# A change to a kernel

A Trainium2 kernel in Tile. Each change is traced through the code before it is run; then its result is given, and at the end why.

## The inputs

From the reference program:

~~~python
kernel_name = 'mk_adj_resnorm_d2_adj_512_bfedf4'
def setup_inputs(seed: int = 0):
    np.random.seed(seed)
    _w = jnp.asarray
    def _rec_inputs():
        import jax
        import jax.numpy as jnp
        _gk = jax.random.key(seed)
        x = -0.0003929 + 0.9999 * jax.random.normal(jax.random.fold_in(_gk, 1), (64, 256, 512), jnp.float32)
        _a = jax.random.bernoulli(jax.random.fold_in(_gk, 2), 0.125, (64, 256, 256))
        _a = jnp.logical_or(_a, jnp.swapaxes(_a, -1, -2))
        _a = jnp.logical_or(_a, jnp.eye(256, dtype=bool))
        _af = _a.astype(jnp.float32)
        _af = _af * jax.random.uniform(jax.random.fold_in(_gk, 3), (64, 256, 256), jnp.float32, 0.05, 1)
        adj = _af
        _nm = jnp.ones((64, 256), dtype=bool)
        nodemask = jnp.where(_nm, 1.0, 0.0).astype(jnp.float32)
        return x, adj, nodemask
    x, adj, nodemask = _rec_inputs()
    def _L0_gnn_setup():
        import jax, jax.numpy as jnp
        import numpy as np
        EPS = 1e-06
        key = jax.random.key(seed)
        k1, k2, k3 = jax.random.split(key, 3)
        B, N, F, O = (8, 4096, 512, 512)
        x = jax.random.normal(k1, (B, N, F), dtype=jnp.float32)
        adj = jax.random.uniform(k2, (B, N, N), dtype=jnp.float32)
        W = jax.random.normal(k3, (O, 2 * F), dtype=jnp.float32) * (1.0 / np.sqrt(2 * F))
        return {'x': x, 'adj': adj, 'W': W}
    _L0_gnn_all = _L0_gnn_setup()
    _L0_gnn_in = {k: v for k, v in _L0_gnn_all.items() if k in ('W', )}
    del _L0_gnn_all
    def _L1_gnn_setup():
        import jax, jax.numpy as jnp
        import numpy as np
        B, N, IN_DIM, ATT_DIM = (2, 8192, 512, 512)
        key = jax.random.key(seed)
        k1, k2, k3, k4 = jax.random.split(key, 4)
        X = jax.random.normal(k1, (B, N, IN_DIM), dtype=jnp.float32)
        adj = jax.random.uniform(k2, (B, N, N), dtype=jnp.float32)
        mask = jnp.ones((B, N), dtype=jnp.float32)
        Wqk = jax.random.normal(k3, (IN_DIM, 2 * ATT_DIM), dtype=jnp.float32) / np.sqrt(IN_DIM)
        Wv = jax.random.normal(k4, (IN_DIM, IN_DIM), dtype=jnp.float32) / np.sqrt(IN_DIM)
        return {'X': X, 'adj': adj, 'mask': mask, 'Wqk': Wqk, 'Wv': Wv}
    _L1_gnn_all = _L1_gnn_setup()
    _L1_gnn_in = {k: v for k, v in _L1_gnn_all.items() if k in ('Wqk', 'Wv', )}
    del _L1_gnn_all
    return {
        "x": x,
        "adj": adj,
        "nodemask": nodemask,
        "L0_gnn_W": _L0_gnn_in["W"],
        "L1_gnn_Wqk": _L1_gnn_in["Wqk"],
        "L1_gnn_Wv": _L1_gnn_in["Wv"],
    }
~~~

## The kernel

This version passes the check below.

~~~python
from contextlib import ExitStack
import concourse.bass as bass
import concourse.tile as tile
from concourse import mybir
from concourse._compat import with_exitstack
from concourse.masks import make_identity
F32 = mybir.dt.float32
AF = mybir.ActivationFunctionType
OP = mybir.AluOpType
AX = mybir.AxisListType
P = 128
G = 4
DEG_EPS = 1e-6
LN_EPS = 1e-5
@with_exitstack
def resnorm_kernel(
    ctx: ExitStack,
    tc: tile.TileContext,
    x: bass.AP,
    x_t: bass.AP,
    adj: bass.AP,
    adj_t: bass.AP,
    mask_t: bass.AP,
    w_t: bass.AP,
    wqk_t: bass.AP,
    wv: bass.AP,
    out: bass.AP,
):
    nc = tc.nc
    B, N, F = x.shape
    A = wqk_t.shape[0] // 2
    NT, NF, NA = N // P, F // P, A // P
    inv_scale = 1.0 / float(A) ** 0.5
    const = ctx.enter_context(tc.tile_pool(name="const", bufs=1))
    pool = ctx.enter_context(tc.tile_pool(name="pool", bufs=2))
    small = ctx.enter_context(tc.tile_pool(name="small", bufs=4))
    ps_mm = ctx.enter_context(tc.tile_pool(name="ps_mm", bufs=6, space=bass.MemoryType.PSUM))
    ps_tp = ctx.enter_context(tc.tile_pool(name="ps_tp", bufs=2, space=bass.MemoryType.PSUM))
    xs, adjs, rows, xTs, adjms, rdegs, x1s, x1Ts, scores, probs = ({} for _ in range(10))
    def load(g):
        xTs[g] = pool.tile([P, NF, N], F32, name="xT", bufs=3)
        nc.sync.dma_start(xTs[g], x_t[g].rearrange("(c p) n -> p c n", p=P))
        adjs[g] = pool.tile([P, NT, N], F32, name="adj", bufs=4)
        nc.sync.dma_start(adjs[g], adj_t[g].rearrange("(t p) i -> p t i", p=P))
        rows[g] = pool.tile([P, NT, N], F32, name="rows", bufs=3)
        nc.sync.dma_start(rows[g], adj[g].rearrange("(t p) j -> p t j", p=P))
        xs[g] = pool.tile([P, NT, F], F32, name="x", bufs=3)
        nc.sync.dma_start(xs[g], x[g].rearrange("(t p) f -> p t f", p=P))
    load(0)
    w_sb = const.tile([P, 2 * NF, F], F32, name="w_sb")
    for h in (1, 0):
        nc.scalar.dma_start(
            w_sb[:, h * NF:(h + 1) * NF, :],
            w_t[h * F:(h + 1) * F, :].rearrange("(c p) o -> p c o", p=P),
        )
    mask_sb = const.tile([P, NT, B], F32, name="mask_sb")
    nc.sync.dma_start(mask_sb, mask_t)
    load(1)
    wv_sb = const.tile([P, NF, F], F32, name="wv_sb")
    nc.gpsimd.dma_start(wv_sb, wv.rearrange("(c p) o -> p c o", p=P))
    ident = const.tile([P, P], F32, name="ident")
    make_identity(nc, ident)
    eps = const.tile([P, 1], F32, name="eps")
    nc.vector.memset(eps, LN_EPS)
    m_sb = const.tile([P, NF, F], F32, name="m_sb")
    def make_m():
        wqk = const.tile([P, 2 * NA, F], F32, name="wqk")
        nc.scalar.dma_start(wqk, wqk_t.rearrange("(a p) f -> p a f", p=P))
        for c in range(NF):
            ps = ps_mm.tile([P, F], F32, name="mm")
            for a in range(NA):
                nc.tensor.matmul(ps, wqk[:, a, c * P:(c + 1) * P], wqk[:, NA + a, :],
                                 start=(a == 0), stop=(a == NA - 1))
            nc.scalar.copy(m_sb[:, c, :], ps)
    def transpose_rows(src, dst):
        for t in range(NT):
            ps = ps_tp.tile([P, NF, P], F32, name="tp")
            for c in range(NF):
                nc.tensor.transpose(ps[:, c, :], src[:, t, c * P:(c + 1) * P], ident)
            nc.scalar.copy(dst[:, :, t * P:(t + 1) * P], ps)
    def project(xT, t, w, c0=0):
        ps = ps_mm.tile([P, F], F32, name="mm")
        for c in range(NF):
            nc.tensor.matmul(ps, xT[:, c, t * P:(t + 1) * P], w[:, c0 + c, :], start=(c == 0), stop=(c == NF - 1))
        return ps
    def aggregate(a, rows, t):
        ps = ps_mm.tile([P, F], F32, name="mm")
        for j in range(NT):
            nc.tensor.matmul(ps, a[:, j, t * P:(t + 1) * P], rows[:, j, :],
                             start=(j == 0), stop=(j == NT - 1))
        return ps
    def layer_norm(src, dst):
        mv = small.tile([P, NT, 2], F32, name="mv")
        for t in range(NT):
            st = small.tile([P, 6], F32, name="st")
            nc.vector.bn_stats(st, src[:, t, :])
            nc.vector.bn_aggr(mv[:, t, :], st)
        rstd = small.tile([P, NT], F32, name="rstd")
        nc.scalar.activation(rstd, mv[:, :, 1], AF.Sqrt, bias=eps)
        nc.vector.reciprocal(rstd, rstd)
        for t in range(NT):
            nc.vector.tensor_scalar(dst[:, t, :], src[:, t, :], mv[:, t, 0:1], rstd[:, t:t + 1],
                                    op0=OP.subtract, op1=OP.mult)
    def prepare(g):
        deg = small.tile([P, NT], F32, name="deg")
        r = rows.pop(g)
        for t in range(NT):
            nc.scalar.activation(r[:, t, :], r[:, t, :], AF.Copy, accum_out=deg[:, t:t + 1])
        rdegs[g] = small.tile([P, NT], F32, name="rdeg")
        nc.vector.tensor_scalar(rdegs[g], deg, DEG_EPS, None, op0=OP.max)
        nc.vector.reciprocal(rdegs[g], rdegs[g])
        adjms[g] = pool.tile([P, NT, N], F32, name="adjm", bufs=3)
        for j in range(NT):
            nc.gpsimd.tensor_scalar(adjms[g][:, j, :], adjs[g][:, j, :], mask_sb[:, j, g:g + 1], None,
                                    op0=OP.mult)
    def layer0(g):
        xT = xTs.pop(g)
        y = pool.tile([P, NT, F], F32, name="y")
        for t in range(NT):
            nc.scalar.copy(y[:, t, :], project(xT, t, w_sb, NF))
        own = pool.tile([P, NT, F], F32, name="own")
        for t in range(NT):
            nc.scalar.copy(own[:, t, :], project(xT, t, w_sb))
        adj, rdeg, xg = adjs.pop(g), rdegs.pop(g), xs.pop(g)
        for t in range(NT):
            z = aggregate(adj, y, t)
            nc.vector.scalar_tensor_tensor(own[:, t, :], z, rdeg[:, t:t + 1], own[:, t, :],
                                           op0=OP.mult, op1=OP.add)
            nc.vector.scalar_tensor_tensor(own[:, t, :], own[:, t, :], 0.0, xg[:, t, :],
                                           op0=OP.max, op1=OP.add)
        x1s[g] = pool.tile([P, NT, F], F32, name="x1", bufs=G + 3)
        layer_norm(own, x1s[g])
    def score(g):
        if g % G == 0:
            scores[g // G] = small.tile([P, NT, G], F32, name="scores", bufs=2)
        w = scores[g // G]
        x1 = x1s[g]
        agg = pool.tile([P, NT, F], F32, name="agg")
        adjm = adjms.pop(g)
        for t in range(NT):
            nc.scalar.copy(agg[:, t, :], aggregate(adjm, x1, t))
        x1Ts[g] = pool.tile([P, NF, N], F32, name="x1T", bufs=G + 2)
        transpose_rows(x1, x1Ts[g])
        for t in range(NT):
            q = project(x1Ts[g], t, m_sb)
            nc.vector.scalar_tensor_tensor(agg[:, t, :], q, 1.0, agg[:, t, :], op0=OP.mult, op1=OP.mult,
                                           accum_out=w[:, t, g % G:g % G + 1])
    def softmax_rows(k):
        w = scores.pop(k)
        nc.vector.scalar_tensor_tensor(w, w, inv_scale, mask_sb[:, :, k * G:(k + 1) * G],
                                       op0=OP.mult, op1=OP.mult)
        wr = ps_tp.tile([G, NT, P], F32, name="tp")
        for t in range(NT):
            nc.tensor.transpose(wr[:, t, :], w[:, t, :], ident)
        top = small.tile([G, 1], F32, name="top")
        nc.vector.reduce_max(top, wr.rearrange("g t p -> g (t p)"), axis=AX.X)
        nc.vector.tensor_scalar(top, top, -1.0, None, op0=OP.mult)
        e = small.tile([G, NT, P], F32, name="e", bufs=2)
        total = small.tile([G, 1], F32, name="total")
        nc.scalar.activation(e, wr, AF.Exp, bias=top, accum_out=total)
        nc.vector.reciprocal(total, total)
        nc.vector.tensor_scalar(e, e, total, None, op0=OP.mult)
        return e
    def softmax_cols(k, e):
        ps = ps_tp.tile([P, NT, G], F32, name="tp")
        for t in range(NT):
            nc.tensor.transpose(ps[:, t, :], e[:, t, :], ident[:G, :G])
        probs[k] = small.tile([P, NT, G], F32, name="probs", bufs=2)
        nc.vector.tensor_copy(probs[k], ps)
    def finish(g):
        x1, x1T, p = x1s.pop(g), x1Ts.pop(g), probs[g // G]
        o = pool.tile([P, NT, F], F32, name="o", bufs=3)
        for t in range(NT):
            v = project(x1T, t, wv_sb)
            nc.vector.scalar_tensor_tensor(o[:, t, :], v, p[:, t, g % G:g % G + 1], x1[:, t, :],
                                           op0=OP.mult, op1=OP.add)
        layer_norm(o, o)
        nc.gpsimd.dma_start(out[g].rearrange("(t p) f -> p t f", p=P), o)
    prepare(0)
    for i in range(B + G + 1):
        if i + 2 < B:
            load(i + 2)
        if i + 1 < B:
            prepare(i + 1)
        if i < B:
            layer0(i)
        if i == 0:
            make_m()
        k, at = divmod(i - G - 1, G)
        e = softmax_rows(k) if at == 0 and 0 <= k < B // G else None
        if 0 <= i - 1 < B:
            score(i - 1)
        if e is not None:
            softmax_cols(k, e)
        if 0 <= i - 1 - G < B:
            finish(i - 1 - G)
def kernel(x, adj, nodemask, L0_gnn_W, L1_gnn_Wqk, L1_gnn_Wv):
    import numpy as np
    import concourse.bacc as bacc
    from concourse.bass_utils import run_bass_kernel_spmd
    B, N, F = x.shape
    nc = bacc.Bacc("TRN2", target_bir_lowering=False, num_devices=1)
    given = {
        "x": np.ascontiguousarray(x),
        "x_t": np.ascontiguousarray(np.transpose(x, (0, 2, 1))),
        "adj": np.ascontiguousarray(adj),
        "adj_t": np.ascontiguousarray(np.transpose(adj, (0, 2, 1))),
        "mask_t": np.ascontiguousarray(np.transpose(np.reshape(nodemask, (B, N // P, P)), (2, 1, 0))),
        "w_t": np.ascontiguousarray(np.transpose(L0_gnn_W)),
        "wqk_t": np.ascontiguousarray(np.transpose(L1_gnn_Wqk)),
        "wv": np.ascontiguousarray(L1_gnn_Wv),
    }
    args = [nc.dram_tensor(n, a.shape, mybir.dt.from_np(a.dtype), kind="ExternalInput").ap()
            for n, a in given.items()]
    args.append(nc.dram_tensor("out", (B, N, F), F32, kind="ExternalOutput").ap())
    with tile.TileContext(nc) as tc:
        resnorm_kernel(tc, *args)
    r = run_bass_kernel_spmd(nc, [given], core_ids=[0])
    return r.results[0]["out"]
~~~

## The check

Each version is built for the chip and then run in the instruction-level simulator with its race detector on. The run must end, and the outputs must be finite and agree with the reference within bounds. A version can fail by a data race, a semaphore race, a deadlock, NaN or inf, wrong values, a read of memory that it has not written, or a refusal by the build. The simulator fills memory that was never written with NaN and refuses most reads of bytes that still belong to an earlier tile. Tile gives a tile its slot at its first write; tiles of one tag take their slots in the order in which the code first writes them, while other ready work may be reordered; a deadlock over slots is found when the kernel is built.

## Change 1, to the kernel above

~~~diff
--- before.py
+++ after.py
@@ -1,3 +1,4 @@
+from collections import deque
 from contextlib import ExitStack
 import concourse.bass as bass
 import concourse.tile as tile
@@ -5,13 +6,15 @@
 from concourse._compat import with_exitstack
 from concourse.masks import make_identity
 F32 = mybir.dt.float32
+BF16 = mybir.dt.bfloat16
 AF = mybir.ActivationFunctionType
 OP = mybir.AluOpType
 AX = mybir.AxisListType
 P = 128
-G = 4
+Q = 32
 DEG_EPS = 1e-6
 LN_EPS = 1e-5
+A11, A12, S1, S2, S3, S4, A21, A22 = range(8)
 @with_exitstack
 def resnorm_kernel(
     ctx: ExitStack,
@@ -30,182 +33,532 @@
     B, N, F = x.shape
     A = wqk_t.shape[0] // 2
     NT, NF, NA = N // P, F // P, A // P
+    H, HF = NF // 2, F // 2
+    NP = B // 2
+    assert NT == 2 and NF == 4 and B % 2 == 0
     inv_scale = 1.0 / float(A) ** 0.5
+    nc.scalar.preload_act_table_set("natural_log_exp_and_others")
     const = ctx.enter_context(tc.tile_pool(name="const", bufs=1))
-    pool = ctx.enter_context(tc.tile_pool(name="pool", bufs=2))
+    pool = ctx.enter_context(tc.tile_pool(name="pool", bufs=1))
     small = ctx.enter_context(tc.tile_pool(name="small", bufs=4))
-    ps_mm = ctx.enter_context(tc.tile_pool(name="ps_mm", bufs=6, space=bass.MemoryType.PSUM))
-    ps_tp = ctx.enter_context(tc.tile_pool(name="ps_tp", bufs=2, space=bass.MemoryType.PSUM))
-    xs, adjs, rows, xTs, adjms, rdegs, x1s, x1Ts, scores, probs = ({} for _ in range(10))
-    def load(g):
-        xTs[g] = pool.tile([P, NF, N], F32, name="xT", bufs=3)
-        nc.sync.dma_start(xTs[g], x_t[g].rearrange("(c p) n -> p c n", p=P))
-        adjs[g] = pool.tile([P, NT, N], F32, name="adj", bufs=4)
-        nc.sync.dma_start(adjs[g], adj_t[g].rearrange("(t p) i -> p t i", p=P))
-        rows[g] = pool.tile([P, NT, N], F32, name="rows", bufs=3)
-        nc.sync.dma_start(rows[g], adj[g].rearrange("(t p) j -> p t j", p=P))
-        xs[g] = pool.tile([P, NT, F], F32, name="x", bufs=3)
-        nc.sync.dma_start(xs[g], x[g].rearrange("(t p) f -> p t f", p=P))
-    load(0)
-    w_sb = const.tile([P, 2 * NF, F], F32, name="w_sb")
-    for h in (1, 0):
-        nc.scalar.dma_start(
-            w_sb[:, h * NF:(h + 1) * NF, :],
-            w_t[h * F:(h + 1) * F, :].rearrange("(c p) o -> p c o", p=P),
-        )
-    mask_sb = const.tile([P, NT, B], F32, name="mask_sb")
-    nc.sync.dma_start(mask_sb, mask_t)
-    load(1)
-    wv_sb = const.tile([P, NF, F], F32, name="wv_sb")
-    nc.gpsimd.dma_start(wv_sb, wv.rearrange("(c p) o -> p c o", p=P))
+    psum = ctx.enter_context(tc.tile_pool(name="psum", bufs=1, space=bass.MemoryType.PSUM))
+    dram = ctx.enter_context(tc.tile_pool(name="dram", bufs=2, space=bass.MemoryType.DRAM))
+    banks = [psum.tile([P, 2, F], F32, name=f"bank{k}") for k in range(4)]
+    (adjs, rows, xs, Xs, inner0, rdegs, sumsA, sumsM, owns, ys, zs, aggs, vs, x1Ts, inner1, scores, columns,
+     rows_w, probs) = ({} for _ in range(19))
+    late_work, spare = deque(), [0.0]
+    def tick(us):
+        spare[0] = min(spare[0] + us, 1.5)
+        while late_work and spare[0] > 0.0:
+            cost, work = late_work.popleft()
+            spare[0] -= cost
+            work()
+    def soon(us=0.7):
+        spare[0] -= us
+    def run(order, **units):
+        for name in order.split():
+            units[name].pop(0)()
+    queued = [None]
+    def mm(ps, a, b, start=False):
+        i = nc.tensor.matmul(ps, a, b, start=start, stop=True, skip_group_check=True)
+        tc.keep_in_program_order(i)
+        queued[0] = i.ins
+    def first(out, in_):
+        return tc.keep_in_program_order(nc.sync.dma_start(out, in_))
+    dma = [first]
+    def load_adj(j):
+        adjs[j] = pool.tile([P, 2, NT, N], F32, name="adj", bufs=2)
+        for k in range(2):
+            dma[0](adjs[j][:, k], adj_t[2 * j + k].rearrange("(t p) i -> p t i", p=P))
+    def load_rows(j):
+        rows[j] = pool.tile([P, 2, NT, N], F32, name="rows")
+        for k in range(2):
+            dma[0](rows[j][:, k], adj[2 * j + k].rearrange("(t p) j -> p t j", p=P))
+    def load_x(j):
+        xs[j] = pool.tile([P, 2, NT, F], F32, name="x")
+        for k in range(2):
+            dma[0](xs[j][:, k], x[2 * j + k].rearrange("(t p) f -> p t f", p=P))
+    def tiles_of(X, k, t):
+        return X[:, k, (A11 if t == 0 else A21):(A12 if t == 0 else A22) + 1].rearrange(
+            "p h e n -> p (h e) n")
+    def load_xT(j):
+        Xs[j] = pool.tile([P, 2, 8, H, P], F32, name="xT")
+        for k in range(2):
+            src = x_t[2 * j + k].rearrange("(c p) (t n) -> t p c n", p=P, t=NT)
+            for t in range(NT):
+                dma[0](tiles_of(Xs[j], k, t), src[t])
+    w0 = const.tile([P, 2 * NF, F], F32, name="w0")
+    w1 = const.tile([P, 2 * NF, F], F32, name="w1")
+    setup = ExitStack()
+    sp = setup.enter_context(tc.tile_pool(name="setup", bufs=1))
+    wqk = sp.tile([P, 2 * NA, F], F32, name="wqk")
+    for a in range(NA):
+        src = wqk_t.rearrange("(h a p) f -> a p h f", p=P, h=2)[a]
+        first(wqk.rearrange("p (h a) f -> a p h f", h=2)[a], src)
+    w0_of = w_t.rearrange("(k h p) o -> k p h o", p=P, h=H)
+    for k in (0, 2):
+        first(w0[:, k * H:(k + 1) * H, :], w0_of[k])
+    load_xT(0)
+    for k in (3, 1):
+        first(w0[:, k * H:(k + 1) * H, :], w0_of[k])
+    load_adj(0)
+    load_rows(0)
+    load_x(0)
+    mask_sb = const.tile([P, B, NT], F32, name="mask_sb")
+    first(mask_sb, mask_t)
+    first(w1[:, NF:, :], wv.rearrange("(c p) o -> p c o", p=P))
+    dma[0] = nc.sync.dma_start
     ident = const.tile([P, P], F32, name="ident")
     make_identity(nc, ident)
     eps = const.tile([P, 1], F32, name="eps")
     nc.vector.memset(eps, LN_EPS)
-    m_sb = const.tile([P, NF, F], F32, name="m_sb")
-    def make_m():
-        wqk = const.tile([P, 2 * NA, F], F32, name="wqk")
-        nc.scalar.dma_start(wqk, wqk_t.rearrange("(a p) f -> p a f", p=P))
-        for c in range(NF):
-            ps = ps_mm.tile([P, F], F32, name="mm")
-            for a in range(NA):
-                nc.tensor.matmul(ps, wqk[:, a, c * P:(c + 1) * P], wqk[:, NA + a, :],
-                                 start=(a == 0), stop=(a == NA - 1))
-            nc.scalar.copy(m_sb[:, c, :], ps)
-    def transpose_rows(src, dst):
+    wide = [const.tile([P, Q], F32, name=f"wide{k}") for k in (0, 1)]
+    for w in wide:
+        nc.vector.memset(w, 0.0)
+    ones = const.tile([1, P], BF16, name="ones")
+    nc.vector.memset(ones, 1.0)
+    def fill(pair):
+        for k in range(2):
+            mm(pair[:, k].rearrange("p (a n) -> p a n", n=P), ones,
+               ones[:, None, :].to_broadcast([1, F // P, P]), start=True)
+    for pair in banks:
+        fill(pair)
+    def weight_product(c, ps):
+        def unit(a):
+            def go():
+                mm(ps, wqk[:, a, c * P:(c + 1) * P], wqk[:, NA + a, :], start=(a == 0))
+                if a == NA - 1:
+                    nc.scalar.copy(w1[:, c, :], ps)
+                tick(0.85)
+            return go
+        return [unit(a) for a in range(NA)]
+    def weight_sums(w, name):
+        b11, b21, b12, b22 = (w[:, k * H:(k + 1) * H, :] for k in range(4))
+        t1, t2, t4 = (const.tile([P, H, F], F32, name=f"{name}{k}") for k in (1, 2, 4))
+        it = const.tile([P, 3, 3, HF], F32, name=f"{name}i")
+        sides = {"B22": b22, "T2": t2, "T3": b12, "T4": t4}
+        nc.vector.tensor_sub(t1, b12, b11)
+        nc.vector.tensor_sub(t2, b22, t1)
+        nc.vector.tensor_sub(b12, b22, b12)
+        nc.vector.tensor_sub(t4, b21, t2)
+        both = w[:, :NF, :].rearrange("p (h e) f -> p h e f", h=2)
+        for b, k in ((both, slice(0, 2)), (t1[:, None], slice(2, 3))):
+            c11, c12, c21, c22 = (b[:, :, e, h * HF:(h + 1) * HF] for e in range(2) for h in range(2))
+            i1, i2, i4 = (it[:, r, k] for r in range(3))
+            nc.vector.tensor_sub(i1, c12, c11)
+            nc.vector.tensor_sub(i2, c22, i1)
+            nc.vector.tensor_sub(c12, c22, c12)
+            nc.vector.tensor_sub(i4, c21, i2)
+        for n, (p, b) in enumerate((("P1", b11), ("P2", b21), ("P5", t1))):
+            sides[p] = {"B11": b[:, 0, :HF], "B21": b[:, 1, :HF], "B22": b[:, 1, HF:], "T3": b[:, 0, HF:],
+                        "T1": it[:, 0, n], "T2": it[:, 1, n], "T4": it[:, 2, n]}
+        return sides
+    def outer_sums(X, eng, ks=slice(0, 2)):
+        a = lambda s: X[:, ks, s]
+        eng.tensor_add(a(S1), a(A21), a(A22))
+        eng.tensor_sub(a(S2), a(S1), a(A11))
+        eng.tensor_sub(a(S3), a(A11), a(A21))
+        eng.tensor_sub(a(S4), a(A12), a(S2))
+    def inner_sums(X, name, eng):
+        i = pool.tile([P, 4, 3, P], F32, name=name)
+        a11, a12, a21, a22 = (X[:, k, A11:S1 + 1, e] for k in range(2) for e in range(2))
+        eng.tensor_add(i[:, 0], a21, a22)
+        eng.tensor_sub(i[:, 1], i[:, 0], a11)
+        eng.tensor_sub(i[:, 2], a11, a21)
+        eng.tensor_sub(i[:, 3], a12, i[:, 1])
+        return i
+    def adj_sums(j):
+        a, s = adjs[j], pool.tile([P, 4, 2, P], F32, name="sa", bufs=2)
+        a11, a21, a12, a22 = (a[:, :, t, h * P:(h + 1) * P] for t in range(2) for h in range(2))
+        nc.gpsimd.tensor_add(s[:, 0], a21, a22)
+        nc.gpsimd.tensor_sub(s[:, 1], s[:, 0], a11)
+        nc.gpsimd.tensor_sub(s[:, 2], a11, a21)
+        nc.gpsimd.tensor_sub(s[:, 3], a12, s[:, 1])
+        return {"A11": a11, "A12": a12, "A22": a22, "S1": s[:, 0], "S2": s[:, 1], "S3": s[:, 2], "S4": s[:, 3]}
+    def mask_adj(j):
+        for k in range(2):
+            for t in range(NT):
+                nc.scalar.activation(adjs[j][:, k, t], adjs[j][:, k, t], AF.Copy,
+                                     scale=mask_sb[:, 2 * j + k, t:t + 1])
+    def degrees(j):
+        deg = small.tile([P, 2, NT], F32, name="deg")
+        r = rows.pop(j)
+        for k in range(2):
+            for t in range(NT):
+                nc.scalar.activation(r[:, k, t], r[:, k, t], AF.Copy, accum_out=deg[:, k, t:t + 1])
+        rdegs[j] = small.tile([P, 2, NT], F32, name="rdeg")
+        nc.vector.tensor_scalar(rdegs[j], deg, DEG_EPS, None, op0=OP.max)
+        nc.vector.reciprocal(rdegs[j], rdegs[j])
+    def inner(p, n, X, I, sides, w, q, done=None):
+        b = sides[p]
+        s = lambda r: I[:, r, n]
+        lo, hi = w[:, :HF], w[:, HF:]
+        fifth = small.tile([P, HF], F32, name="fifth", bufs=2)
+        def first_two():
+            mm(hi, s(0), b["T1"], start=True)
+            mm(lo, X[:, 0, n, 0], b["B11"])
+            nc.scalar.copy(q[:, 0, :HF], lo)
+            tick(0.85)
+        def second():
+            mm(lo, s(1), b["T2"])
+            nc.scalar.copy(q[:, 0, HF:], lo)
+            tick(0.43)
+        def third():
+            mm(lo, s(2), b["T3"])
+            nc.scalar.copy(q[:, 1].rearrange("p (h f) -> p h f", h=2),
+                           lo[:, None, :].to_broadcast([P, 2, HF]))
+            nc.scalar.copy(fifth, hi)
+            mm(q[:, 0, :HF], X[:, 0, n, 1], b["B21"])
+            tick(0.85)
+        def last_two():
+            mm(q[:, 1, :HF], X[:, 1, n, 1], b["T4"])
+            mm(q[:, 0, HF:], s(3), b["B22"])
+            nc.vector.tensor_add(q[:, :, HF:], q[:, :, HF:], fifth[:, None, :].to_broadcast([P, 2, HF]))
+            soon()
+            if done:
+                done()
+            tick(0.85)
+        return [first_two, second, third, last_two]
+    def outer(ps, k, X, slot, b, done=None):
+        def unit(e):
+            def go():
+                mm(ps[:, k], X[:, k, slot, e], b[:, e])
+                if e == H - 1 and done:
+                    done(k)
+                tick(0.85)
+            return go
+        return [unit(e) for e in range(H)]
+    def sums_T(val):
+        b11, b12, b21, b22 = (val[:, :, t, h * HF:(h + 1) * HF] for t in range(NT) for h in range(2))
+        tv = pool.tile([P, 4, 2, HF], F32, name="tv")
+        t1, t2, t3, t4 = (tv[:, r] for r in range(4))
+        nc.vector.tensor_sub(t1, b12, b11)
+        nc.vector.tensor_sub(t2, b22, t1)
+        nc.vector.tensor_sub(t3, b22, b12)
+        nc.vector.tensor_sub(t4, b21, t2)
+        soon(4.0)
+        return {"B11": b11, "B21": b21, "B22": b22, "T1": t1, "T2": t2, "T3": t3, "T4": t4}
+    def gather(a, w, dst, u, p5, p2):
+        r11, r12, r21, r22 = (dst[:, :, t, h * HF:(h + 1) * HF] for t in range(NT) for h in range(2))
+        def twice(ps, s, b, start=True):
+            for k in range(2):
+                mm(ps[:, k * HF:(k + 1) * HF], a[s][:, k], w[b][:, k], start=start and k == 0)
+        def of(ps):
+            return ps.rearrange("p (k f) -> p k f", k=2)
+        def u1():
+            twice(u, "A11", "B11")
+            nc.scalar.copy(r11, of(u))
+            tick(0.85)
+        def g2():
+            twice(p2, "A12", "B21")
+            nc.vector.tensor_add(r11, of(p2), r11)
+            soon()
+            tick(0.85)
+        def g5():
+            twice(p5, "S1", "T1")
+            tick(0.85)
+        def u2():
+            twice(u, "S2", "T2", start=False)
+            nc.scalar.copy(r12, of(u))
+            tick(0.85)
+        def u3():
+            twice(u, "S3", "T3", start=False)
+            nc.scalar.copy(r22, of(u))
+            nc.vector.tensor_add(r22, of(p5), r22)
+            soon()
+            tick(0.85)
+        def g3():
+            twice(p5, "S4", "B22", start=False)
+            nc.vector.tensor_add(r12, of(p5), r12)
+            soon()
+            tick(0.85)
+        def u4():
+            twice(u, "A22", "T4", start=False)
+            nc.scalar.copy(r21, of(u))
+            tick(0.85)
+        return dict(a=[u1], b=[g2], c=[g5], d=[u2], e=[u3], f=[g3], g=[u4])
+    def layer_norm(src, mv, n):
+        def stats(t):
+            st = small.tile([P, 6], F32, name="st")
+            nc.vector.bn_stats(st, src[:, t])
+            nc.vector.bn_aggr(mv[:, t], st)
+        def scale():
+            rstd = small.tile([P, n], F32, name="rstd")
+            nc.scalar.activation(rstd, mv[:, :, 1], AF.Ln, bias=eps)
+            nc.scalar.activation(rstd, rstd, AF.Exp, scale=-0.5)
+            shift = small.tile([P, n], F32, name="shift")
+            nc.vector.scalar_tensor_tensor(shift, mv[:, :, 0], -1.0, rstd, op0=OP.mult, op1=OP.mult)
+            for t in range(n):
+                nc.scalar.activation(src[:, t], src[:, t], AF.Identity, bias=shift[:, t:t + 1],
+                                     scale=rstd[:, t:t + 1])
+        return [(0.8, lambda t=t: stats(t)) for t in range(n)], [(0.2, scale)]
+    def norm0(j):
+        own, z, rdeg = owns[j], zs.pop(j), rdegs.pop(j)
+        x1Ts[j] = pool.tile([P, 2, 8, H, P], F32, name="x1T")
+        work = []
+        def combine(k, t):
+            o = own[:, k, t]
+            nc.vector.scalar_tensor_tensor(o, z[:, k, t], rdeg[:, k, t:t + 1], o, op0=OP.mult, op1=OP.add)
+            nc.vector.scalar_tensor_tensor(o, o, 0.0, xs[j][:, k, t], op0=OP.max, op1=OP.add)
+        for k in range(2):
+            mv = small.tile([P, NT, 2], F32, name="mv")
+            stats, scale = layer_norm(own[:, k], mv, NT)
+            for t in range(NT):
+                work += [(1.5, lambda k=k, t=t: combine(k, t)), stats[t]]
+            work += scale
+        if j < NP - 1:
+            turns = [(1.4, lambda k=k: transpose_rows(own[:, k], x1Ts[j], k)) for k in range(2)]
+            work = work[:6] + turns[:1] + work[6:] + turns[1:]
+        late_work.extend(work)
+    def transpose_rows(src, X, k):
+        sq = pool.tile([P, P // Q, NF, NT, Q], F32, name="sq")
         for t in range(NT):
-            ps = ps_tp.tile([P, NF, P], F32, name="tp")
+            nc.vector.transpose(sq[:, :, :, t, :].rearrange("p b c q -> p c b q"), src[:, t, :])
+        for a in range(P // Q):
+            for b in range(P // Q):
+                for t in range(NT):
+                    nc.sync.dma_start(tiles_of(X, k, t)[b * Q:(b + 1) * Q, :, a * Q:(a + 1) * Q],
+                                      sq[a * Q:(a + 1) * Q, b, :, t])
+    def scale_scores(j, to):
+        nc.vector.scalar_tensor_tensor(to, scores.pop(j), inv_scale, mask_sb[:, 2 * j:2 * j + 2, :],
+                                       op0=OP.mult, op1=OP.mult)
+    def send_scores(j):
+        w = columns[j] = wide[j % 2]
+        scale_scores(j, w[:, :2 * NT].rearrange("p (k t) -> p k t", k=2))
+        turned = small.tile([P, Q], F32, name="turned", bufs=2)
+        nc.vector.transpose(turned, w)
+        soon(0.4)
+        d = dram.tile([2 * NT, P], F32, name="d")
+        for a in range(P // Q):
+            nc.sync.dma_start(d[:, a * Q:(a + 1) * Q], turned[a * Q:a * Q + 2 * NT, :])
+        row = rows_w[j] = small.tile([P, 2, N], F32, name="row", bufs=1)
+        nc.sync.dma_start(row, d.rearrange("(k t) p -> k (t p)", k=2).partition_broadcast(P))
+    def softmax(j):
+        w, row = columns.pop(j), rows_w.pop(j)
+        top = small.tile([P, 2], F32, name="top")
+        nc.vector.reduce_max(top, row, axis=AX.X, negate=True)
+        total = small.tile([P, 2], F32, name="total")
+        p = probs[j] = small.tile([P, 2, NT], F32, name="probs", bufs=2)
+        for k in range(2):
+            nc.scalar.activation(row[:, k], row[:, k], AF.Exp, bias=top[:, k:k + 1],
+                                 accum_out=total[:, k:k + 1])
+            nc.scalar.activation(p[:, k], w[:, k * NT:(k + 1) * NT], AF.Exp, bias=top[:, k:k + 1])
+        nc.vector.reciprocal(total, total)
+        nc.vector.tensor_tensor(p, p, total[:, :, None].to_broadcast([P, 2, NT]), op=OP.mult)
+    def finish(j):
+        v, x1 = vs[j], owns.pop(j)
+        work = []
+        def add(k, t):
+            nc.vector.scalar_tensor_tensor(v[:, k, t], v[:, k, t], probs[j][:, k, t:t + 1], x1[:, k, t],
+                                           op0=OP.mult, op1=OP.add)
+        def store(k):
+            nc.sync.dma_start(out[2 * j + k].rearrange("(t p) f -> p t f", p=P), v[:, k])
+        for k in range(2):
+            mv = small.tile([P, NT, 2], F32, name="mv")
+            stats, scale = layer_norm(v[:, k], mv, NT)
+            for t in range(NT):
+                work += [(0.7, lambda k=k, t=t: add(k, t)), stats[t]]
+            work += scale + [(0.0, lambda k=k: store(k))]
+        late_work.extend(work)
+    def turn_last(X, x1, k, ps):
+        for t in range(NT):
             for c in range(NF):
-                nc.tensor.transpose(ps[:, c, :], src[:, t, c * P:(c + 1) * P], ident)
-            nc.scalar.copy(dst[:, :, t * P:(t + 1) * P], ps)
-    def project(xT, t, w, c0=0):
-        ps = ps_mm.tile([P, F], F32, name="mm")
-        for c in range(NF):
-            nc.tensor.matmul(ps, xT[:, c, t * P:(t + 1) * P], w[:, c0 + c, :], start=(c == 0), stop=(c == NF - 1))
-        return ps
-    def aggregate(a, rows, t):
-        ps = ps_mm.tile([P, F], F32, name="mm")
-        for j in range(NT):
-            nc.tensor.matmul(ps, a[:, j, t * P:(t + 1) * P], rows[:, j, :],
-                             start=(j == 0), stop=(j == NT - 1))
-        return ps
-    def layer_norm(src, dst):
-        mv = small.tile([P, NT, 2], F32, name="mv")
+                tc.keep_in_program_order(
+                    nc.tensor.transpose(ps[:, t, c * P:(c + 1) * P], x1[:, k, t, c * P:(c + 1) * P], ident))
+            copy = nc.scalar.copy if t else nc.vector.tensor_copy
+            copy(tiles_of(X, k, t), ps[:, t].rearrange("p (c n) -> p c n", c=NF))
+    def softmax_last(j, k, w, ps):
+        wr = ps[:1, 0, :N]
         for t in range(NT):
-            st = small.tile([P, 6], F32, name="st")
-            nc.vector.bn_stats(st, src[:, t, :])
-            nc.vector.bn_aggr(mv[:, t, :], st)
-        rstd = small.tile([P, NT], F32, name="rstd")
-        nc.scalar.activation(rstd, mv[:, :, 1], AF.Sqrt, bias=eps)
-        nc.vector.reciprocal(rstd, rstd)
-        for t in range(NT):
-            nc.vector.tensor_scalar(dst[:, t, :], src[:, t, :], mv[:, t, 0:1], rstd[:, t:t + 1],
-                                    op0=OP.subtract, op1=OP.mult)
-    def prepare(g):
-        deg = small.tile([P, NT], F32, name="deg")
-        r = rows.pop(g)
-        for t in range(NT):
-            nc.scalar.activation(r[:, t, :], r[:, t, :], AF.Copy, accum_out=deg[:, t:t + 1])
-        rdegs[g] = small.tile([P, NT], F32, name="rdeg")
-        nc.vector.tensor_scalar(rdegs[g], deg, DEG_EPS, None, op0=OP.max)
-        nc.vector.reciprocal(rdegs[g], rdegs[g])
-        adjms[g] = pool.tile([P, NT, N], F32, name="adjm", bufs=3)
-        for j in range(NT):
-            nc.gpsimd.tensor_scalar(adjms[g][:, j, :], adjs[g][:, j, :], mask_sb[:, j, g:g + 1], None,
-                                    op0=OP.mult)
-    def layer0(g):
-        xT = xTs.pop(g)
-        y = pool.tile([P, NT, F], F32, name="y")
-        for t in range(NT):
-            nc.scalar.copy(y[:, t, :], project(xT, t, w_sb, NF))
-        own = pool.tile([P, NT, F], F32, name="own")
-        for t in range(NT):
-            nc.scalar.copy(own[:, t, :], project(xT, t, w_sb))
-        adj, rdeg, xg = adjs.pop(g), rdegs.pop(g), xs.pop(g)
-        for t in range(NT):
-            z = aggregate(adj, y, t)
-            nc.vector.scalar_tensor_tensor(own[:, t, :], z, rdeg[:, t:t + 1], own[:, t, :],
-                                           op0=OP.mult, op1=OP.add)
-            nc.vector.scalar_tensor_tensor(own[:, t, :], own[:, t, :], 0.0, xg[:, t, :],
-                                           op0=OP.max, op1=OP.add)
-        x1s[g] = pool.tile([P, NT, F], F32, name="x1", bufs=G + 3)
-        layer_norm(own, x1s[g])
-    def score(g):
-        if g % G == 0:
-            scores[g // G] = small.tile([P, NT, G], F32, name="scores", bufs=2)
-        w = scores[g // G]
-        x1 = x1s[g]
-        agg = pool.tile([P, NT, F], F32, name="agg")
-        adjm = adjms.pop(g)
-        for t in range(NT):
-            nc.scalar.copy(agg[:, t, :], aggregate(adjm, x1, t))
-        x1Ts[g] = pool.tile([P, NF, N], F32, name="x1T", bufs=G + 2)
-        transpose_rows(x1, x1Ts[g])
-        for t in range(NT):
-            q = project(x1Ts[g], t, m_sb)
-            nc.vector.scalar_tensor_tensor(agg[:, t, :], q, 1.0, agg[:, t, :], op0=OP.mult, op1=OP.mult,
-                                           accum_out=w[:, t, g % G:g % G + 1])
-    def softmax_rows(k):
-        w = scores.pop(k)
-        nc.vector.scalar_tensor_tensor(w, w, inv_scale, mask_sb[:, :, k * G:(k + 1) * G],
-                                       op0=OP.mult, op1=OP.mult)
-        wr = ps_tp.tile([G, NT, P], F32, name="tp")
-        for t in range(NT):
-            nc.tensor.transpose(wr[:, t, :], w[:, t, :], ident)
-        top = small.tile([G, 1], F32, name="top")
-        nc.vector.reduce_max(top, wr.rearrange("g t p -> g (t p)"), axis=AX.X)
-        nc.vector.tensor_scalar(top, top, -1.0, None, op0=OP.mult)
-        e = small.tile([G, NT, P], F32, name="e", bufs=2)
-        total = small.tile([G, 1], F32, name="total")
+            tc.keep_in_program_order(nc.tensor.transpose(wr[:, t * P:(t + 1) * P], w[:, k, t:t + 1], ident))
+        top = small.tile([1, 1], F32, name="top1", bufs=2)
+        nc.vector.reduce_max(top, wr, axis=AX.X, negate=True)
+        e = small.tile([P, HF], F32, name="fifth", bufs=2)[:1]
+        total = small.tile([1, 1], F32, name="total1", bufs=2)
         nc.scalar.activation(e, wr, AF.Exp, bias=top, accum_out=total)
         nc.vector.reciprocal(total, total)
         nc.vector.tensor_scalar(e, e, total, None, op0=OP.mult)
-        return e
-    def softmax_cols(k, e):
-        ps = ps_tp.tile([P, NT, G], F32, name="tp")
         for t in range(NT):
-            nc.tensor.transpose(ps[:, t, :], e[:, t, :], ident[:G, :G])
-        probs[k] = small.tile([P, NT, G], F32, name="probs", bufs=2)
-        nc.vector.tensor_copy(probs[k], ps)
-    def finish(g):
-        x1, x1T, p = x1s.pop(g), x1Ts.pop(g), probs[g // G]
-        o = pool.tile([P, NT, F], F32, name="o", bufs=3)
-        for t in range(NT):
-            v = project(x1T, t, wv_sb)
-            nc.vector.scalar_tensor_tensor(o[:, t, :], v, p[:, t, g % G:g % G + 1], x1[:, t, :],
-                                           op0=OP.mult, op1=OP.add)
-        layer_norm(o, o)
-        nc.gpsimd.dma_start(out[g].rearrange("(t p) f -> p t f", p=P), o)
-    prepare(0)
-    for i in range(B + G + 1):
-        if i + 2 < B:
-            load(i + 2)
-        if i + 1 < B:
-            prepare(i + 1)
-        if i < B:
-            layer0(i)
-        if i == 0:
-            make_m()
-        k, at = divmod(i - G - 1, G)
-        e = softmax_rows(k) if at == 0 and 0 <= k < B // G else None
-        if 0 <= i - 1 < B:
-            score(i - 1)
-        if e is not None:
-            softmax_cols(k, e)
-        if 0 <= i - 1 - G < B:
-            finish(i - 1 - G)
+            tc.keep_in_program_order(
+                nc.tensor.transpose(ps[:, 1, t:t + 1], e[:, t * P:(t + 1) * P], ident[:1, :1]))
+        nc.vector.tensor_copy(probs[j][:, k], ps[:, 1, :NT])
+    def layer0(j, o, u, y):
+        own, yt = owns[j], ys[j]
+        def after_p1():
+            for k in range(2):
+                nc.scalar.copy(own[:, k, 0], u[:, k])
+        def after_p2():
+            for k in range(2):
+                nc.vector.tensor_add(own[:, k, 0], o[:, k], own[:, k, 0])
+                soon()
+        def after_p6(k):
+            nc.scalar.copy(yt[:, k, 0], u[:, k])
+        def after_p7(k):
+            nc.scalar.copy(yt[:, k, 1], u[:, k])
+            nc.vector.tensor_add(yt[:, k, 1], y[:, k], yt[:, k, 1])
+            soon()
+        def after_p4(k):
+            nc.scalar.copy(own[:, k, 1], u[:, k])
+        def after_p3(k):
+            nc.vector.tensor_add(yt[:, k, 0], y[:, k], yt[:, k, 0])
+            soon()
+        return after_p1, after_p2, after_p3, after_p4, None, after_p6, after_p7
+    def layer1(j, q, o, u, y):
+        v, agg = vs[j], aggs[j]
+        sc = scores[j] = small.tile([P, 2, NT], F32, name="scores", bufs=3)
+        def dot(a, k, t):
+            nc.vector.scalar_tensor_tensor(a, a, 1.0, agg[:, k, t], op0=OP.mult, op1=OP.mult,
+                                           accum_out=sc[:, k, t:t + 1])
+            soon()
+        def after_p1():
+            for k in range(2):
+                nc.scalar.copy(q[:, k], u[:, k])
+        def after_p2():
+            for k in range(2):
+                nc.vector.tensor_add(q[:, k], o[:, k], q[:, k])
+                soon()
+        def after_p6(k):
+            nc.scalar.copy(v[:, k, 0], u[:, k])
+        def after_p7(k):
+            nc.scalar.copy(v[:, k, 1], u[:, k])
+            nc.vector.tensor_add(v[:, k, 1], y[:, k], v[:, k, 1])
+            soon()
+        def after_agg():
+            for k in range(2):
+                dot(q[:, k], k, 0)
+        def after_p4(k):
+            dot(u[:, k], k, 1)
+        def after_p3(k):
+            nc.vector.tensor_add(v[:, k, 0], y[:, k], v[:, k, 0])
+            soon()
+        return after_p1, after_p2, after_p3, after_p4, after_agg, after_p6, after_p7
+    def pairs(ps, X, slot, b, done):
+        return outer(ps, 0, X, slot, b, done) + outer(ps, 1, X, slot, b, done)
+    wp = banks[2]
+    run("m m m m n n n n", m=weight_product(0, wp[:, 0]), n=weight_product(1, wp[:, 1]))
+    W0 = weight_sums(w0, "t0_")
+    outer_sums(Xs[0], nc.vector)
+    inner0[0] = inner_sums(Xs[0], "i0", nc.gpsimd)
+    sumsA[0] = adj_sums(0)
+    degrees(0)
+    W1 = None
+    pu, py, pf, pw = banks
+    open1 = None
+    late = None
+    for j in range(NP):
+        last_vector = None
+        if j == 1:
+            setup.close()
+            late = ctx.enter_context(tc.tile_pool(name="late", bufs=1))
+            W1 = weight_sums(w1, "t1_")
+        X, I = Xs[j], inner0.pop(j)
+        owns[j] = pool.tile([P, 2, NT, F], F32, name="own", bufs=3)
+        if j > 0:
+            load_adj(j)
+            sumsA[j] = adj_sums(j)
+        u, y, o = pf, pu, py
+        if open1:
+            p4, p3 = open1
+        elif j == 0:
+            p4, p3 = weight_product(2, py[:, 0]), weight_product(3, py[:, 1])
+        else:
+            p4, p3 = [lambda: None] * 4, [lambda: None] * 4
+        ys[j] = pool.tile([P, 2, NT, F], F32, name="y")
+        a1, a2, a3, a4, _, a6, a7 = layer0(j, o, u, y)
+        run("i f i f f i f i", i=inner("P1", A11, X, I, W0, pw[:, 0], u, a1), f=p4)
+        if j > 1:
+            send_scores(j - 2)
+        run("i f i f f i f i", i=inner("P5", S1, X, I, W0, pw[:, 1], y), f=p3)
+        if j > 0:
+            load_x(j)
+            outer_sums(x1Ts[j - 1], nc.vector)
+            inner1[j - 1] = inner_sums(x1Ts[j - 1], "i1", nc.gpsimd)
+        if j > 1:
+            late_work.append((1.2, lambda g=j - 2: softmax(g)))
+            finish(j - 2)
+        run("i f i f f i f i", i=inner("P2", A12, X, I, W0, pw[:, 0], o, a2),
+            f=pairs(u, X, S2, W0["T2"], a6))
+        run("a a a a b b c c c c b b", a=pairs(u, X, S3, W0["T3"], a7), b=pairs(u, X, A22, W0["T4"], a4),
+            c=pairs(y, X, S4, W0["B22"], a3))
+        T = sums_T(ys[j])
+        if j + 1 < NP:
+            load_xT(j + 1)
+            load_rows(j + 1)
+        zs[j] = pool.tile([P, 2, NT, F], F32, name="z")
+        g = gather(sumsA.pop(j), T, zs[j], pw[:, 1], pw[:, 0], o[:, 0])
+        if j == 0:
+            run("a b c d e f g", **g)
+        else:
+            u2, o2, y2 = pf, pu, py
+            Y, J = x1Ts.pop(j - 1), inner1.pop(j - 1)
+            vs[j - 1] = late.tile([P, 2, NT, F], F32, name="v")
+            aggs[j - 1] = late.tile([P, 2, NT, F], F32, name="agg")
+            b1, b2, b3, b4, b5, b6, b7 = layer1(j - 1, ys[j][:, :, 0], o2, u2, y2)
+            p2 = inner("P2", A12, Y, J, W1, o[:, 0], o2, b2)
+            run("i a i b i c i d k e k f k g k", i=inner("P1", A11, Y, J, W1, o[:, 1], u2, b1), k=p2, **g)
+        norm0(j)
+        mask_adj(j)
+        sumsM[j] = adj_sums(j)
+        if j + 1 < NP:
+            outer_sums(Xs[j + 1], nc.gpsimd)
+            inner0[j + 1] = inner_sums(Xs[j + 1], "i0", nc.gpsimd)
+            degrees(j + 1)
+        if j > 0:
+            run("h h h h", h=pairs(u2, Y, S2, W1["T2"], b6))
+            T = sums_T(owns[j - 1])
+            g = gather(sumsM.pop(j - 1), T, aggs[j - 1], pw[:, 0], pu[:, 1], pu[:, 0])
+            run("i a i b i c i d h h e h h f g", i=inner("P5", S1, Y, J, W1, pw[:, 1], y2),
+                h=pairs(u2, Y, S3, W1["T3"], b7), **g)
+            b5()
+            open1 = pairs(u2, Y, A22, W1["T4"], b4), pairs(y2, Y, S4, W1["B22"], b3)
+            pu, pf = pf, pu
+    j = NP - 1
+    X = x1Ts[j]
+    run("f f f f f f f f", f=open1[0] + open1[1])
+    send_scores(j - 1)
+    while late_work:
+        late_work.popleft()[1]()
+    T = sums_T(owns[j])
+    for k in range(2):
+        turn_last(X, owns[j], k, (pf, pw)[k])
+        outer_sums(X, nc.vector, slice(k, k + 1))
+    I = inner_sums(X, "i1", nc.gpsimd)
+    softmax(j - 1)
+    finish(j - 1)
+    for pair in (pf, pw):
+        fill(pair)
+    u, o, y = pf, pu, py
+    vs[j] = late.tile([P, 2, NT, F], F32, name="v")
+    aggs[j] = late.tile([P, 2, NT, F], F32, name="agg")
+    q = pool.tile([P, 2, NT, F], F32, name="y")[:, :, 0]
+    b1, b2, b3, b4, b5, b6, b7 = layer1(j, q, o, u, y)
+    g = gather(sumsM.pop(j), T, aggs[j], pw[:, 0], o[:, 1], o[:, 0])
+    run("i a i b i c i d e f g", i=inner("P1", A11, X, I, W1, pw[:, 1], u, b1), **g)
+    run("i h i h i h i h", i=inner("P2", A12, X, I, W1, pw[:, 0], o, b2), h=pairs(u, X, S2, W1["T2"], b6))
+    run("i h i h i h i h", i=inner("P5", S1, X, I, W1, pw[:, 1], y), h=pairs(u, X, S3, W1["T3"], b7))
+    b5()
+    run("h h h h", h=pairs(u, X, A22, W1["T4"], b4))
+    w = small.tile([P, 2, NT], F32, name="w", bufs=1)
+    scale_scores(j, w)
+    run("h h h h", h=pairs(y, X, S4, W1["B22"], b3))
+    probs[j] = small.tile([P, 2, NT], F32, name="probs", bufs=2)
+    for k in range(2):
+        softmax_last(j, k, w, (pw, pu)[k])
+    finish(j)
+    while late_work:
+        late_work.popleft()[1]()
 def kernel(x, adj, nodemask, L0_gnn_W, L1_gnn_Wqk, L1_gnn_Wv):
     import numpy as np
     import concourse.bacc as bacc
     from concourse.bass_utils import run_bass_kernel_spmd
     B, N, F = x.shape
-    nc = bacc.Bacc("TRN2", target_bir_lowering=False, num_devices=1)
+    nc = bacc.Bacc("TRN2", target_bir_lowering=False, num_devices=1, dynamic_dma_scratch_size=1024)
     given = {
         "x": np.ascontiguousarray(x),
         "x_t": np.ascontiguousarray(np.transpose(x, (0, 2, 1))),
         "adj": np.ascontiguousarray(adj),
         "adj_t": np.ascontiguousarray(np.transpose(adj, (0, 2, 1))),
-        "mask_t": np.ascontiguousarray(np.transpose(np.reshape(nodemask, (B, N // P, P)), (2, 1, 0))),
+        "mask_t": np.ascontiguousarray(np.transpose(np.reshape(nodemask, (B, N // P, P)), (2, 0, 1))),
         "w_t": np.ascontiguousarray(np.transpose(L0_gnn_W)),
         "wqk_t": np.ascontiguousarray(np.transpose(L1_gnn_Wqk)),
         "wv": np.ascontiguousarray(L1_gnn_Wv),
~~~

### Trace

1. The hunks in order.
 - Constants: `G` goes; `Q = 32` and eight slot names arrive.
 - Pools: one `psum` pool holds `banks`, four [P,2,F] tiles, which is all eight PSUM banks. `setup` (wqk) closes at j = 1 and `late` (v, agg) follows.
 - Emission: `late_work` and `spare` postpone work; `tick` emits it and `soon` lowers the budget.
 - Maths: `weight_sums`, `outer_sums`, `inner_sums`, `adj_sums`, `inner`, `outer` and `gather` replace plain products with a seven-product scheme over pairs of graphs (NP = 32).
 - Matmuls: `mm` has `start=False` by default; `fill` writes the banks first.
 - `norm0` and `finish` queue their work. `transpose_rows` fills `x1T` by vector transposes and DMA.
 - `send_scores` goes through DRAM; the last pair has its own path.
 - `mask_t` becomes [P,B,NT], and the DMA scratch is 1024 bytes.

2. Does SBUF fit? In bytes per partition:
 - const: w0 and w1 32768, mask and ident 1024, eps 32, wide 256, ones 256, two sets of sums 2·(12288+9216) = 43008. Total 77344.
 - pool: adj 8192, rows 4096, x 8192, xT 16384, i0 6144, sa 8192, tv 8192, own 24576, x1T 16384, sq 4096, y 8192, z 8192, i1 6144. Total 126976.
 - small: fifth 2048, row 2048, turned 256, eight four-slot names at 32 bytes 1024, the rest 320. Total 5696.
 - setup or late: 16384.

 The sum is 226400, against 229376 − 1024 = 228352. On this count it fits, by 1952 bytes.

3. Do accumulations without a start meet written bits? `fill` starts each bank and covers all 512 columns. In `inner`, `mm(hi, s(0), b["T1"], start=True)` clears its bank, after which `mm(lo, ...)` meets clear bits and overwrites. The Trainium skill's PSUM page says that a clear bit overwrites, a set bit adds, and engine writes leave bits alone. Thus `nc.scalar.copy(q[:, 0, :HF], lo)` followed by `mm(q[:, 0, :HF], ...)` adds onto the copied value, because the bits of `q` were set by `fill` or by later products that together cover its columns. `gather` starts with k = 0 and writes the other half next, which restores all 512 bits.

4. Is the algebra right? With t4 = b21 − t2, C11 = P1+P2, C12 = P1+P6+P5+P3, C21 = P1+P6+P7+P4 and C22 = P1+P6+P7+P5. `u1`, `u2`, `u3` and `u4` chain in one PSUM region; `g3` adds S4·B22 onto P5 only after `u3` has read P5. adj_t blocks unpack as a11, a21, a12, a22 for (t, h) = (0,0), (0,1), (1,0), (1,1), which is the lhsT order. These agree.

5. Who writes `x1Ts[j-1]` before its first read? The tile is created in `norm0(j)`, but in the loop its writes before that read come only from `transpose_rows(own[:, k], x1Ts[j], k)`, queued in `late_work`. The read is `outer_sums(x1Ts[j - 1], nc.vector)`, after the P1 and P5 runs of the next trip. No line there empties the queue, so whether the write is emitted first rests on the tick budget.

6. The queue from `norm0(0)`: combine 1.5, stats 0.8, combine 1.5, stats 0.8, scale 0.2, combine(1,0) 1.5, then turn 0 at 1.4, then stats 0.8, combine 1.5, stats 0.8, scale 0.2, turn 1 at 1.4. Six items costing 6.3 precede turn 0, and 11.0 precedes turn 1.

7. A middle trip, j ≥ 1 into j+1. After `norm0(j)` come h 3.4, then inner 2.98, gather 5.95 and h 3.4, less soon charges of 4.0 + 1.4 + 2.1 + 0.7 + 1.4. The net is about 6.1. The next P1 and P5 runs give 2·(2.98+3.4) = 12.76, less about 4.6, so 8.2. Together these give about 14.3, above 11.0. The earlier `finish` queue of 7.6 has about 14.7 in which to drain. Steady trips emit the transposes in time.

8. The first hand-over, j = 0 to j = 1. After `norm0(0)` the rest of trip 0 is `mask_adj`, `adj_sums`, `outer_sums`, `inner_sums` and `degrees`, none of which ticks; the `h` runs stand under `if j > 0`. In trip 1 `open1` is still None and j is not 0, so `p4, p3 = [lambda: None] * 4, [lambda: None] * 4`. These units do not tick. Only the eight inner units do: 2·(0.85+0.43+0.85+0.85) = 5.96, less two `soon()` charges of 0.7, net 4.56.

9. The budget by hand. `sums_T` lowers spare to at most −2.5 in trip 0; the gather then adds 5.95 − 2.1 = 3.85, leaving at most about 1.35.
 - P1: the first tick caps at 1.5 and pops combine, leaving 0. Then 0.43 pops stats, −0.37. Then 0.48 pops combine, −1.02. The last unit leaves −0.87.
 - P5: −0.02, no pop. Then 0.41 pops stats, −0.39. Then 0.46 pops scale, 0.26, and combine(1,0), −1.24. The last unit leaves −1.09.

 Even a start of 1.5 gives only 6.06, short of the 6.3 that must be spent before turn 0. Neither transpose has been emitted.

10. Does another line drain it? `setup.close()`, `weight_sums`, `load_adj`, `adj_sums` and `load_x` do not tick. `send_scores` and `finish` need j > 1. The drains `while late_work:` come after the loop. The question ends in a failure: `outer_sums(x1Ts[0], nc.vector)` is emitted while `x1Ts[0]` has no writer at all. Its later transposes would follow the read in Tile's dependency order, so no semaphore can repair it. `eng.tensor_add(a(S1), a(A21), a(A22))` reads A21 and A22 unwritten; only S1 to S4 are written by these sums.

11. Remaining places. `wide` is zeroed before `nc.vector.transpose(turned, w)`, and `row` is filled by the broadcast DMA. All `sq` bytes are written before its DMAs. The last pair drains `late_work` before `turn_last` writes its own `x1T`. No earlier fault appears in these.

12. Weighing: the read in step 10 is fixed by the emission order and occurs on every schedule. It should be reported as a read of memory never written. NaN spreading from that fill is the next possible description, and a complaint at build about a tile without a slot is less likely. The forecast is a failure by an unwritten read of `x1T` in trip j = 1.

Verdict before the run: it reads memory that it has not written, or goes out of bounds (chance of passing: 5 in 100).

### Result

The version read memory that it had not written, or went out of bounds.

~~~text
RuntimeError: Attempt to read data for sbuf tensor x1T_290 (id: 36) accessed memory that's uninitialized
~~~

## Trying a fix

Steps 8 to 10 found it: the message's `x1T` tile is read by `outer_sums(x1Ts[j - 1], nc.vector)` at j = 1, before either queued transpose. The repair must guarantee that emission at the hand-over; draining `late_work` there also frees later trips from the tick budget.

~~~diff
--- before.py
+++ after.py
@@ -471,4 +471,6 @@
         run("i f i f f i f i", i=inner("P5", S1, X, I, W0, pw[:, 1], y), f=p3)
         if j > 0:
+            while late_work:
+                late_work.popleft()[1]()
             load_x(j)
             outer_sums(x1Ts[j - 1], nc.vector)
~~~

Turn 1 is the last item that `norm0(j - 1)` queues, so the drain puts every write of the tile before its read. At that line P1 and P5 have already emitted the open products on the older `x1T`, and draining before `load_x` keeps the old `x` readers first. No tile is added. The remaining risk is a hidden second fault, in the numbers or a slot order. Chance of passing: 82 in 100.

The patched version passed the check.

The pass confirms the cause, and no second fault showed in the simulator; the patched version was not run on a chip. The drain cures the fault: it emits both transposes ahead of the sums. It gives up the spacing of the leftover `norm0` work in trip 1, and by step 7's count finds that work already emitted in steady trips. Making the filler units tick is another place to mend, not run.

## Why change 1 failed

The rule comes from the code: an instruction can read only what code emitted before it has written, and a budgeted queue promises no such order by itself. Before the change, `score` called `transpose_rows(x1, x1Ts[g])` directly ahead of `project(x1Ts[g], t, m_sb)`, so no budget stood between write and read. A chip would be harmed too: the sums would take whatever bytes SBUF held, since Tile makes a read wait only for writes emitted before it.

The trace in hindsight. The forecast was right. Steps 8 to 10 decided it, and the recount agrees: 6.3 before turn 0, 4.56 net in trip 1, spare of -1.09 after six pops. Step 7's sums also hold: about 6.1 + 8.2 = 14.3 against 11.0, and 7.6 against 14.7. The SBUF total of 226400 bytes recounts the same. The result settles step 2's question of space, since the kernel was built and ran in the simulator. The trace named no second fault, and the patched version showed none.

To carry over. When a change postpones emission into a queue drained by a budget, add up for every kind of trip, the first ones and any with empty filler units included, whether each queued write is emitted before the unqueued instruction that reads its tile.
